# A change to a kernel

A Trainium2 kernel in raw Bass. Each change is traced through the code before it is run; then its result is given, and at the end why.

## The inputs

From the reference program:

~~~python
kernel_name = 'mk_conv_seq_d4_conv_nhwc96_r2_2deded'
~~~

The reference program's inputs, by name, type and shape:

~~~text
x: float32 [8, 64, 64, 48]
L0_conv_w_qkv: float32 [48, 144]
L0_conv_b_qkv: float32 [144]
L0_conv_w_ln: float32 [48, 48]
L0_conv_b_ln: float32 [48]
L0_conv_bn_gamma: float32 [48]
L0_conv_bn_beta: float32 [48]
L0_conv_bn_mean: float32 [48]
L0_conv_bn_var: float32 [48]
L0_conv_w1: float32 [1, 1, 96, 96]
L0_conv_b1: float32 [96]
L0_conv_w2: float32 [3, 3, 96, 96]
L0_conv_b2: float32 [96]
L0_conv_w3: float32 [1, 1, 96, 48]
L0_conv_b3: float32 [48]
L1_conv_dw_kernel: float32 [3, 3, 1, 48]
L1_conv_dw_bias: float32 [48]
L1_conv_pw_kernel: float32 [1, 1, 48, 48]
L1_conv_pw_bias: float32 [48]
L1_conv_gamma: float32 [48]
L1_conv_beta: float32 [48]
L1_conv_moving_mean: float32 [48]
L1_conv_moving_var: float32 [48]
L2_conv_Wr: float32 [48, 4]
L2_conv_br: float32 [4]
L2_conv_Wpw: float32 [4, 48, 192]
L2_conv_bpw: float32 [4, 192]
L2_conv_Wdw: float32 [4, 3, 3, 192]
L2_conv_bdw: float32 [4, 192]
L2_conv_Wpwl: float32 [4, 192, 48]
L2_conv_bpwl: float32 [4, 48]
L2_conv_g1: float32 [192]
L2_conv_b1: float32 [192]
L2_conv_m1: float32 [192]
L2_conv_v1: float32 [192]
L2_conv_g2: float32 [192]
L2_conv_b2: float32 [192]
L2_conv_m2: float32 [192]
L2_conv_v2: float32 [192]
L2_conv_g3: float32 [48]
L2_conv_b3: float32 [48]
L2_conv_m3: float32 [48]
L2_conv_v3: float32 [48]
L3_conv_dw_kernel: float32 [3, 3, 1, 48]
L3_conv_dw_bias: float32 [48]
L3_conv_pw_kernel: float32 [1, 1, 48, 48]
L3_conv_pw_bias: float32 [48]
L3_conv_gamma: float32 [48]
L3_conv_beta: float32 [48]
L3_conv_moving_mean: float32 [48]
L3_conv_moving_var: float32 [48]
~~~

## The kernel

This version passes the check below. Parts that the changes do not touch are left out, as marked.

~~~python
from contextlib import ExitStack
import concourse.bass as bass
from concourse import mybir
F32 = mybir.dt.float32
F32R = mybir.dt.float32r
ALU = mybir.AluOpType
ACT = mybir.ActivationFunctionType
AX = mybir.AxisListType
IMAGES, H, W, C = 8, 64, 64, 48
C2 = 2 * C
TOKENS = H * W
PAIRS = H // 2
HALF = TOKENS // 2
STEP = 2
RUN = PAIRS // STEP
EXPERTS = 4
# ... lines 17 to 19 left out
TAPS = 9
WP = W + 2
BANK = 512
# ... lines 23 to 29 stand in the diff
BN_EPS = 1e-3
SLOPE = 0.2
# ... lines 32 to 41 left out
Y_ALL = Y_B3 + 1
E_BOTTOM, E_OTHER, E_ALL = M1, M1 + M2, M1 + 3 * M2
SPARE = ODD_AT - C
APART = C2 - 2 * SPARE
# ... lines 46 to 52 stand in the diff
    def __init__(self, banks, readers, first_free=False):
        assert len(readers) % 2 == 0
        self.banks, self.readers, self.first_free = banks, readers, first_free
    def bank(self, k):
        return self.banks[k % 2]
    def take(self, pe, image, k):
        sem, each, nth = self.readers[k - 2]
        if k >= 2:
            pe.wait_ge(sem, image * each + nth)
        elif not self.first_free and (not isinstance(image, int) or image > 0):
            pe.wait_ge(sem, image * each)
        return self.banks[k % 2]
# ... lines 65 to 68 left out
        self.engine, self.image, self.k = engine, image, 0
# ... lines 70 to 75 left out
def columns(ap, offset, dims):
    return bass.AP(ap.tensor, ap.offset + offset, [list(ap.ap[0])] + [list(d) for d in dims])
# ... lines 78 to 80 left out
def conv_chain_kernel(nc, a, out):
    ctx = ExitStack()
    with ctx:
        def sb(name, shape, dt=F32):
            return ctx.enter_context(nc.sbuf_tensor(name, shape, dt))
# ... lines 86 to 89 left out
        col0 = sb("col0", [P2, Z_ROWS])
# ... lines 91 to 97 stand in the diff
        invm, shiftm = sb("invm", [128, 2, 2]), sb("shiftm", [128, 2, 2])
        inv0 = sb("inv0", [C + 1, 1])
# ... lines 100 to 106 stand in the diff
        b2s = sb("b2s", [C2, 1])
        wt_h, wt_l = ({n: sb(f"wt_{part}{n}", [128, 5, P2], F32R) for n in (L1, L3)} for part in "hl")
        conv_bias = sb("conv_bias", [P2, 2])
        wpw = sb("wpw", [C2, EXPERTS, M])
        wr, br = sb("wr", [P2, EXPERTS]), sb("br", [128, EXPERTS])
# ... lines 112 to 136 stand in the diff
        y1_h, y1_h_again = (y1_parts[0:C2, part, :, :] for part in range(2))
        y2 = [t[0:C2, 0:2, :].rearrange("p a n -> p (a n)") for t in (xq, y1)]
# ... lines 139 to 146 left out
        dwa = sb("dwa", [128, H, W])
        dwb = sb("dwb", [128, PAIRS, W])
# ... lines 149 to 154 stand in the diff
        def scratch(partitions, width):
            at = scratch_used[0]
# ... lines 157 to 160 left out
        wqkv, wln, w1a, w1b = scratch(C + 1, 3 * C), scratch(C, C), scratch(C, C2), scratch(C2 + 1, C2)
        bn_fold = scratch(C + 1, P2 + 1)
        wv_t, p1, p1b = scratch(C, C + 1), scratch(C, C2 + 1), scratch(C, C2 + 1)
# ... lines 164 to 171 left out
        banks = [ctx.enter_context(nc.psum_tensor(f"bank{n}", [128, BANK], F32)) for n in range(8)]
# ... lines 173 to 175 left out
        cleared, masks_ready = sem("cleared"), sem("masks_ready")
        prep_pe, prep_dve, prep_act = (sem(n) for n in ("prep_pe", "prep_dve", "prep_act"))
        x_loaded = sem("x_loaded")
        xt_done, qk_done, g_done, m2_done, xqt_done = (sem(n) for n in ("xt_done", "qk_done", "g_done", "m2_done", "xqt_done"))
        conv1_done, conv2_done, w3_done, l1_done = (sem(n) for n in ("conv1_done", "conv2_done", "w3_done", "l1_done"))
        rw_done, expand_done, project_done, l3_done, outt_done = (sem(n) for n in ("rw_done", "expand_done", "project_done", "l3_done", "outt_done"))
        xcm_ready, squared, q4_ready, root_q, root_k = (sem(n) for n in ("xcm_ready", "squared", "q4_ready", "root_q", "root_k"))
        norm_q, norm_k = sem("norm_q"), sem("norm_k")
        u_ready, q_scaled, k_scaled = sem("u_ready"), sem("q_scaled"), sem("k_scaled")
        gs_ready, gt_done = sem("gs_ready"), sem("gt_done")
        gt_ready, w1_ready = sem("gt_ready"), sem("w1_ready")
        xq_ready, y1_slope, y1_max, y1h_ready, y1l_ready, y1l_last = (
            sem(n) for n in ("xq_ready", "y1_slope", "y1_max", "y1h_ready", "y1l_ready", "y1l_last"))
# ... lines 189 to 192 left out
        tap1_ready, edge_cleared, y1l_edges = sem("tap1_ready"), sem("edge_cleared"), sem("y1l_edges")
        apart_copied, shifts_copied = ([sem(f"{n}_copied{p}") for p in range(PIECES)] for n in ("apart", "shifts"))
        diag_ready, taps_done = sem("diag_ready"), sem("taps_done")
        h1b_ready, h1a_ready, h2_ready = (sem(n) for n in ("h1b_ready", "h1a_ready", "h2_ready"))
        v3_ready, ah3_ready, al3_ready = (sem(n) for n in ("v3_ready", "ah3_ready", "al3_ready"))
        sync_waits = sem("sync_waits")
        outc_ready, ot_ready, stored = sem("outc_ready"), sem("ot_ready"), sem("stored")
        attn_chain, attn2_chain = Chain(sem("attn_chain"), 7), Chain(sem("attn2_chain"), 2)
        weight_chain = Chain(sem("weight_chain"), 11)
        rk_ready, mean_sum, pc_ready = sem("rk_ready"), sem("mean_sum"), sem("pc_ready")
        project_weight_chain = Chain(sem("project_weight_chain"), 4)
        tap_step, x2_read = sem("tap_step"), sem("x2_read")
        one_placed, xt_loaded = sem("one_placed"), sem("xt_loaded")
        A_XT, A_QK, A_G, A_M2, A_XQ = 0, 4, 8, 9, 10
# ... lines 207 to 213 stand in the diff
                      + [(rwz_ready, 1, 1), (h1b_ready, 6, 2)]
                      + [(h1b_ready, 6, n + 3) for n in range(4)] + [(h1a_ready, 8, n + 1) for n in range(8)])
# ... lines 216 to 228 stand in the diff
        OTHER_UNITS = PAIRS // UNIT_ROWS
        UNITS = OTHER_UNITS + H // UNIT_ROWS
# ... lines 231 to 261 left out
        LAST = IMAGES - 1
# ... lines 263 to 265 left out
        tok_flat = tok[:, :, :, :].rearrange("p i b c -> p (i b c)")
        tap_diag = tok_flat[:, 0:TAPS * 128]
        dyn_last = tok_flat[:, TAPS * 128:TAPS * 128 + Y_ALL]
        ot_apart = tok_flat[:, RUN * TOK:RUN * TOK + 2 * RUN * C]
        def dyn_of(image):
            return dyn_last if image is LAST else dyn[:, :]
        def outc_of(image):
            return xcm[0:P2, :] if image is LAST - 1 else outc
        def ot_of(image):
            return ot_apart if image is LAST - 1 else ot
# ... lines 276 to 309 left out
        for par in range(2):
# ... lines 311 to 325 left out
        for r0, rows, src in ((U_BPW, EXPERTS, a["L2_conv_bpw"]), (U_BDW, EXPERTS, a["L2_conv_bdw"]),
                              (U_WDW, EXPERTS * TAPS, a["L2_conv_Wdw"].rearrange("e h w m -> (e h w) m"))):
            load(tab192[r0:r0 + rows, :], src)
        cleared_tiles = [w1b, tab96, w3p, pw[L1], pw[L3], wr]
        def y1_tokens(k):
            return y1[:, k % Y1_BUFFERS, :].rearrange("p (j w) -> p j w", w=W)
# ... lines 332 to 339 stand in the diff
            if not isinstance(value, int) or value > 0:
                engine.wait_ge(semaphore, value)
# ... lines 342 to 348 stand in the diff
            for n, tile in enumerate(cleared_tiles):
                nc.vector.memset(tile[:], 0.0).then_inc(cleared, 1)
            steps = [0]
            def step(instruction, name=None):
                instruction.then_inc(prep_dve, 1)
                steps[0] += 1
                dve.wait_ge(prep_dve, steps[0])
                if name is not None:
                    marks[name] = steps[0]
            step(nc.vector.memset(inv0[:], 1.0))
# ... lines 359 to 367 stand in the diff
                step(nc.vector.tensor_tensor(inv, inv, gamma, ALU.mult))
                step(nc.vector.tensor_tensor(shift, inv, mean, ALU.mult))
                step(nc.vector.tensor_tensor(shift, beta, shift, ALU.subtract))
            dve.wait_ge(prep_pe, 1)
# ... lines 372 to 379 left out
            for at in (C, P2):
# ... lines 381 to 387 stand in the diff
            step(nc.vector.tensor_reduce(qk_mean[:, :], qk, axis=AX.X, op=ALU.add))
# ... lines 389 to 391 left out
            dve.wait_ge(prep_pe, 4)
            step(nc.vector.tensor_copy(p1[:, 0:C], banks[4][0:C, 0:C]))
            step(nc.vector.tensor_copy(p1[:, C:C + 1], banks[4][0:C, C:C + 1]))
            step(nc.vector.tensor_copy(p1b[:, C:C2], banks[4][0:C, 0:C]))
# ... lines 396 to 402 stand in the diff
                w2_src = w2_f.rearrange("p (t o) -> p t o", t=TAPS)
# ... lines 404 to 420 left out
                step(nc.vector.tensor_copy(colm[:, :, :], banks[6][:, 0:2 * 64].rearrange("p (c u) -> p c u", c=2)[:, :, 0:U_ROWS]), "columns")
# ... lines 422 to 471 left out
                step(nc.vector.memset(h1a[:, :, 0:WP:WP - 1], 0.0))
# ... lines 473 to 488 stand in the diff
            def norms_of_q(image):
                dve.wait_ge(q4_ready, image + 1)
# ... lines 491 to 496 left out
            def norms_end(image):
                attn2_chain.begin(dve, image)
# ... lines 499 to 506 stand in the diff
                dve.wait_ge(g_done, 2 * image + 2)
                for at in (0, ODD_AT):
# ... lines 509 to 528 stand in the diff
                    chosen = range(done, done + steps_at[place])[steps]
# ... lines 530 to 563 left out
            def h1b_rows(f, n):
                par, g = n % 2, n // 2
                r0 = 1 + 2 * ROWS * g + par
                dve.wait_ge(expand_done, 13 * f + n + 2)
                nc.vector.tensor_scalar(h1b[:, r0:r0 + 2 * ROWS - 1:2, 1:W + 1],
                                        ring_b.bank(B_E + n)[:, :].rearrange("p (j w) -> p j w", w=W),
                                        dyn_of(f)[:, Y_B1 + 1:Y_B1 + 2], 0.0, ALU.add, ALU.max).then_inc(h1b_ready, 1)
            def conv1_out(image, f):
                if image is not None:
                    after(dve, l3_done, PCHUNKS * (image - 1))
# ... lines 574 to 587 stand in the diff
                    dve.wait_ge(y1_max, CHUNKS * image + CHUNKS)
                    dve.wait_ge(y1h_ready, CHUNKS * image + CHUNKS)
                    nc.vector.tensor_tensor(y1_view(y1_l, CHUNKS - 1), y1_tokens(CHUNKS - 1),
                                            y1_view(y1_h, CHUNKS - 1).bitcast(F32), ALU.subtract).then_inc(y1l_last, 1)
# ... lines 592 to 633 left out
            def mean_out(f):
# ... lines 635 to 637 left out
                nc.vector.scalar_tensor_tensor(out=mean_b[:, :], in0=ones[0:P2, :], scalar=mean[:, 0:1], in1=ones[0:P2, :],
                                               op0=ALU.mult, op1=ALU.mult).then_inc(mean_ready, 1)
            def route(f):
                dve.wait_ge(rw_done, f + 1)
                nc.vector.scalar_tensor_tensor(out=rwz[:, :], in0=ring_b.bank(B_RW)[:, 0:EXPERTS], scalar=1.0 / TOKENS, in1=br[:, :],
                                               op0=ALU.mult, op1=ALU.add).then_inc(rwz_ready, 1)
            def mix(chain, dst, src):
                chain(nc.vector.tensor_scalar(dst, src[:, 0, :], rw[0:dst.shape[0], 0:1], None, ALU.mult))
                for e in range(1, EXPERTS):
                    chain(nc.vector.scalar_tensor_tensor(out=dst, in0=src[:, e, :], scalar=rw[0:dst.shape[0], e:e + 1],
                                                         in1=dst, op0=ALU.mult, op1=ALU.add))
            def mix_weights(f):
                weight_chain.begin(dve, f)
                dve.wait_ge(rw_ready, f + 1)
                weight_chain(nc.vector.tensor_tensor(prod[:, :, :], lin[:, :, :], columns(rw[:, :], 0, [[0, Y_ALL], [1, EXPERTS]]), ALU.mult))
                weight_chain(nc.vector.tensor_reduce(dyn_of(f), prod[:, :, :], axis=AX.X, op=ALU.add))
                weight_chain(nc.vector.tensor_tensor(dyn_of(f), dyn_of(f), lin_const[:, :], ALU.add))
                mix(weight_chain, wk[:, :], wpw[:, :, :])
# ... lines 656 to 660 left out
                weight_chain.end()
            def mix_project(f):
                project_weight_chain.begin(dve, f)
                mix(project_weight_chain, pk[:, :, :].rearrange("p c f -> p (c f)"),
                    wpl[:, :, :, :].rearrange("p e c f -> p e (c f)"))
                project_weight_chain.end()
            def project_weights():
                nc.vector.tensor_copy(pc[:, 0, :], pk[:, 0, :]).then_inc(pc_ready, 1)
                for half in range(2):
                    nc.vector.tensor_scalar(pc[:, 1 + half, :], pk[:, 1, :], mask_half[:, half:half + 1], None, ALU.mult)\
                        .then_inc(pc_ready, 1)
            def iteration(f, attn, back):
# ... lines 673 to 679 stand in the diff
# ... lines 680 to 714 left out
                else:
                    route(f)
                    mix_weights(f)
                    mix_project(f)
                    project_weights()
                    norms_of_q(attn)
                    sums_apart(attn)
                    norms_end(attn)
                    sums_out(attn)
# ... lines 724 to 728 left out
                conv1_weights(attn)
                h1b_rows(f, 1)
                if back is None:
                    mix_project(f)
                    project_weights()
                conv1_out(attn, f)
            def last_iteration(f, back):
                conv2_out(f, back)
# ... lines 737 to 761 left out
                for n in range(1, 4):
                    h1b_rows(f, n)
                mix_project(f)
                dve.wait_ge(project_done, 2 * PCHUNKS * f)
                project_weights()
                dve.wait_ge(h1b_ready, H1B_WRITES * (f + 1))
                third, fourth = LAST_STEPS.index((4, 5)), LAST_STEPS.index((4, 8))
                depthwise_last(slice(0, third))
# ... lines 770 to 798 left out
        def x_rows(image):
# ... lines 800 to 810 stand in the diff
            below, above = slice(r0 + 2, r0 + rows + 2), slice(r0, r0 + rows)
            here, behind = slice(r0, r0 + rows), slice(r0 + 1, r0 + rows + 1)
            own, dst = a_parts[n][:, :, :, :].bitcast(F32), b_parts.bitcast(F32)
            for to, frm in ((own[C:ODD_AT, :, behind, :], own[0:SPARE, :, below, :]),
# ... lines 815 to 817 left out
                to, frm = (t.rearrange("p a h w -> p a (h w)") for t in (to, frm))
                sp.dma_start(to, frm).then_inc(b_copied[n][m], 16)
            for to, frm in ((dst[APART:APART + rest, :, here, :], own[2 * SPARE:C, :, below, :]),
                            (dst[APART + rest:128, :, here, :], own[ODD_AT:P2, :, above, :])):
                to, frm = (t.rearrange("p a h w -> p a (h w)") for t in (to, frm))
# ... lines 823 to 855 left out
        def store(sp, image, chunks=range(4), steps=range(STEP)):
# ... lines 857 to 865 left out
        def beside_l1(sp, f, quarters):
            for m in quarters:
                chunks = min(m + 2, PCHUNKS)
                wait(sp, ah1_ready, PCHUNKS * f + chunks)
                wait(sp, al1_ready, PCHUNKS * f + chunks)
                wait(sp, conv2_done, CHUNKS * f + m + 2)
                copy_beside(sp, L1, m)
        def beside_l3(sp, b, l1_images, quarters=range(PCHUNKS)):
# ... lines 874 to 880 left out
        def _(sp):
# ... lines 882 to 896 left out
            for n in (L1, L3):
                for src, tile in zip(wt_beside[n], (wt_h[n], wt_l[n])):
                    dst = tile[:, :, :].bitcast(F32)
                    rest = C - 2 * SPARE
                    for to, frm in ((dst[C:ODD_AT, 0:3, :], src[0:SPARE, :, :]), (dst[P2:128, 0:3, :], src[SPARE:2 * SPARE, :, :]),
# ... lines 902 to 904 left out
                        sp.dma_start(to, frm).then_inc(wt_placed, 16)
# ... lines 906 to 913 stand in the diff
# ... lines 914 to 932 left out
            sp.wait_ge(stored, 16 * STORES * (IMAGES + 1))
        @block.gpsimd
        def _(pool):
            nc.gpsimd.memset(ident[:, :], 0.0).then_inc(masks_ready, 1)
            nc.gpsimd.memset(gram_mask[:, :], 0.0).then_inc(masks_ready, 1)
# ... lines 938 to 945 stand in the diff
                    pool.wait_ge(y1h_ready, CHUNKS * image + k + 1)
                    pool.wait_ge(y1_max, CHUNKS * image + k + 1)
# ... lines 948 to 960 left out
        def _(pe):
            def transpose_x(image, chunks):
                for n in chunks:
                    if n == 0:
                        pe.wait_ge(xt_loaded, 16 * XT_LOADS * (image + 1))
                        after(pe, one_placed, image)
# ... lines 967 to 977 stand in the diff
            nc.tensor.matmul(banks[2][0:P2 + 1, 0:3 * C], bn_fold[:, :], wqkv[:, :], start=True, stop=True).then_inc(prep_pe, 1)
            nc.tensor.matmul(banks[3][0:C, 0:C + 1], wqkv[:, 2 * C:3 * C], bn_fold[:, ODD_AT:], start=True, stop=True).then_inc(prep_pe, 1)
# ... lines 980 to 982 left out
            nc.tensor.matmul(banks[4][0:C, 0:C + 1], wln[:, :], wv_t[:, :], start=True, stop=True).then_inc(prep_pe, 1)
# ... lines 984 to 994 stand in the diff
                    nc.tensor.matmul(banks[6][half * M2:(half + 1) * M2, 64:64 + U_ROWS], tab192[:, M1:M],
                                     ident[0:U_ROWS, 0:U_ROWS], start=True, stop=True).then_inc(prep_pe, 1)
            def prepare_biases():
                pe.wait_ge(prep_dve, marks["columns"])
                for n, (layer, t) in enumerate(((L1, T_DWB1), (L3, T_DWB3))):
                    nc.tensor.matmul(banks[7][0:P2, 64 + n:65 + n], pw[layer][0:C, :], col96[0:C, t:t + 1],
                                     start=True, stop=True).then_inc(prep_pe, 1)
            def attention_scores(image, rounds):
                for r in rounds:
# ... lines 1004 to 1011 left out
                    for m in range(4):
                        i = 4 * r + m
                        for par, rows in enumerate((slice(0, ODD_AT), slice(ODD_AT, P2 + 1))):
                            last = nc.tensor.matmul(score_bank(2 * r + par)[:, m * C2:(m + 1) * C2],
# ... lines 1016 to 1018 left out
            def attention_sums(image, runs):
                bank = ring_a.bank(A_G)
                if runs.start == 0:
                    ring_a.take(pe, image, A_G)
                    pe.wait_ge(k_scaled, image + 1)
                    pe.wait_ge(x_loaded, 16 * X_LOADS * (image + 1))
                for i in runs:
                    for par, at in enumerate((0, ODD_AT)):
                        last = nc.tensor.matmul(bank[at:at + C, 0:SUMS], token(par, i, K_AT, C), token(par, i, X_AT, SUMS),
                                                start=i == 0, stop=i == RUN - 1)
                        if i == RUN - 1:
# ... lines 1030 to 1065 stand in the diff
                    bank = ring_c.take(pe, image, C_2 + k)
                    piece = min((k + 1) // 2, PIECES - 1)
                    def pixels(kh, kw):
# ... lines 1069 to 1078 left out
                    for kh in range(3):
                        rows, cols = pixels(kh, 0)
                        last = nc.tensor.matmul(bank[0:C2, :], w2_row[:, kh, :], y1_l[:, rows, cols], start=False, stop=kh == 2)
# ... lines 1082 to 1127 left out
            def expand(image, n):
                bank = ring_b.take(pe, image, B_E + n)
                par, g = n % 2, (n if n < 4 else n - 4) // 2
                parts = (((E_OTHER, g), (E_BOTTOM, g + 2)) if n < 4 else ((0, g),))
                for part, (at, g) in enumerate(parts):
                    last = expand_rows(bank[:, :], at, par, slice(g * ROWS, (g + 1) * ROWS), part == 0, part == len(parts) - 1)
                last.then_inc(expand_done, 1)
# ... lines 1135 to 1266 left out
                iteration(f, f + 1, f - 1)
# ... lines 1268 to 1273 stand in the diff
            def x_out(image, chunks):
# ... lines 1275 to 1278 left out
            def scores_out(image, groups):
# ... lines 1280 to 1291 stand in the diff
            def root_of_k(image):
# ... lines 1293 to 1319 stand in the diff
                _, dst, c, _ = unit(n)
                if n == OTHER_UNITS:
# ... lines 1322 to 1327 stand in the diff
                taps, dst, c = last_unit(n)
                nc.scalar.activation(dst, taps[0], ACT.Identity, bias=dyn_last[:, Y_DWB + c:Y_DWB + c + 1],
                                     scale=dyn_last[:, Y_DW + c * TAPS:Y_DW + c * TAPS + 1]).then_inc(tap1_ready, 1)
# ... lines 1331 to 1410 left out
            def h1a_rows(f, n):
                par, g = n % 2, (n - 4) // 2
                r0 = 1 + 2 * ROWS * g + par
                act.wait_ge(expand_done, 13 * f + n + 2)
                nc.scalar.activation(h1a[:, r0:r0 + 2 * ROWS - 1:2, 1:W + 1],
                                     ring_b.bank(B_E + n)[:, :].rearrange("p (j w) -> p j w", w=W), ACT.Relu,
                                     bias=dyn_of(f)[:, Y_B1:Y_B1 + 1]).then_inc(h1a_ready, 1)
# ... lines 1418 to 1536 left out
~~~

## The check

Each version is built for the chip and then run in the instruction-level simulator with its race detector on. The run must end, and the outputs must be finite and agree with the reference within bounds. A version can fail by a data race, a semaphore race, a deadlock, NaN or inf, wrong values, a read of memory that it has not written, or a refusal by the build. The simulator fills memory that was never written with NaN and refuses most reads of bytes that still belong to an earlier tile.

## Change 1, to the kernel above

~~~diff
--- before.py
+++ after.py
@@ -23,7 +23,7 @@
 CHUNKS = TOKENS // BANK
 PCHUNKS = HALF // BANK
 ROWS = BANK // W
-Q_AT, X_AT, ONE_AT, K_AT, TOK = 0, C, 2 * C, 2 * C + 1, 3 * C + 1
+X_AT, ONE_AT, K_AT, TOK = 0, C, C + 1, 2 * C + 1
 ODD_AT = 64
 P2 = ODD_AT + C
 SUMS = 2 * C + 1
@@ -46,7 +46,7 @@
 B_COPIES, WT_COPIES, X2_COPIES = 6, 24, 8
 THIRD = C2 // 3
 W2_LOADS = 6
-X_LOADS, XT_LOADS, STORES = STEP, 2 * STEP, 2 * STEP
+X_LOADS, XT_LOADS, STORES = 2 * STEP, 2 * STEP, 2 * STEP
 Y1_BUFFERS = 3
 PIECES = 4
 class Ring:
@@ -91,7 +91,7 @@
         b2c = sb("b2c", [C2, 1])
         ident = sb("ident", [128, 128])
         ones = sb("ones", [128, 128])
-        gram_mask = sb("gram_mask", [SUMS, C])
+        gram_mask = sb("gram_mask", [SUMS, P2])
         pick = sb("pick", [C2, P2], F32R)
         mask_half = sb("mask_half", [128, 2])
         inv96, shift96 = sb("inv96", [P2, 4]), sb("shift96", [P2, 4])
@@ -100,7 +100,7 @@
         qk_mean = sb("qk_mean", [P2 + 1, 2])
         qkw = sb("qkw", [P2 + 1, C2])
         wva_aug = sb("wva_aug", [SUMS, C2])
-        w1_cur = sb("w1_cur", [C2 + 1, C2])
+        w1_q, w1_x = sb("w1_q", [P2, C2]), sb("w1_x", [P2 + 1, C2])
         w2_h, w2_l = sb("w2_h", [128, TAPS, C2], F32R), sb("w2_l", [128, TAPS, C2], F32R)
         w2_row = sb("w2_row", [C2, 3, C2], F32R)
         w3p = sb("w3p", [C2, ODD_AT])
@@ -112,25 +112,23 @@
         wpl = sb("wpl", [128, EXPERTS, 2, C])
         lin, lin_const = sb("lin", [128, Y_ALL, EXPERTS]), sb("lin_const", [128, Y_ALL])
         s1, s2, u, r = (sb(n, [128, k, 2 * RUN]) for n, k in (("s1", 2), ("s2", 1), ("u", 2), ("r", 1)))
-        twin = sb("twin", [P2, C])
-        gt, gm = sb("gt", [SUMS, C]), sb("gm", [SUMS, C])
-        rk = sb("rk", [C, 1])
+        twin = sb("twin", [P2, P2])
+        rk = sb("rk", [P2, 1])
+        gs = sb("gs", [P2, SUMS])
         msum, mean = sb("msum", [P2, PCHUNKS]), sb("mean", [P2, 1])
         rwz, rw = sb("rwz", [128, EXPERTS]), sb("rw", [128, EXPERTS])
         dyn = sb("dyn", [128, Y_ALL])
         routed = sb("routed", [P2, M])
         wk, mean_b = routed[0:C2, :], routed[:, 0:128]
-        gs = sb("gs", [P2, SUMS])
         ew_h, ew_l = (sb(n, [C2, E_ALL], F32R) for n in ("ew_h", "ew_l"))
-        mixed = sb("mixed", [128, 2 * C])
-        pk = mixed[:, :].rearrange("p (c f) -> p c f", c=2)
-        prod = mixed[:, 0:Y_ALL * EXPERTS].rearrange("p (y e) -> p y e", e=EXPERTS)
         pc = sb("pc", [128, 3, C])
         with nc.sbuf_tensor("y1_low", [128, (H + 2) * WP], F32R) as y1_low:
             y1_l = y1_low[0:C2, :].rearrange("p (h w) -> p h w", w=WP)
         tok = sb("tok", [128, RUN, 2, TOK])
+        q2 = sb("q2", [128, RUN, P2])
         xcm = sb("xcm", [P2 + 1, RUN * 128])
-        xq = sb("xq", [C2 + 1, 2, BANK])
+        xq = sb("xq", [P2, 2, BANK])
+        gt, gm = xq[0:SUMS, 0, 0:P2], xq[0:SUMS, 0, 128:128 + P2]
         y1_buffers = sb("y1", [P2, Y1_BUFFERS, BANK])
         y1, x2_m = y1_buffers[0:C2, :, :], y1_buffers[:, :, :]
         y1_parts = sb("y1_parts", [128, 2, H + 2, WP], F32R)
@@ -149,6 +147,9 @@
         dwa_flat, dwb_flat = dwa[:, :, :].rearrange("p h w -> p (h w)"), dwb[:, :, :].rearrange("p h w -> p (h w)")
         outc = dwa_flat[0:P2, HALF:2 * HALF]
         q4 = dwa_flat[:, 0:2 * RUN * C]
+        mixed = dwa_flat[:, 2 * RUN * C:2 * RUN * C + 2 * C]
+        pk = mixed.rearrange("p (c f) -> p c f", c=2)
+        prod = mixed[:, 0:Y_ALL * EXPERTS].rearrange("p (y e) -> p y e", e=EXPERTS)
         ot = dwb_flat[:, 0:2 * RUN * C]
         h1a_flat = h1a[:, :, :].rearrange("p h w -> p (h w)")
         scratch_used = [0]
@@ -207,7 +208,7 @@
         ring_a = Ring(banks[0:2], [(xcm_ready, 4, n + 1) for n in range(4)]
                       + [(squared, 16, 2 * n + 2) for n in (2, 3, 6, 7)]
                       + [(gt_ready, 2, 2), (w1_ready, 1, 1)]
-                      + [(xq_ready, CHUNKS, n + 1) for n in range(CHUNKS)])
+                      + [(xq_ready, PCHUNKS, n + 1) for n in range(PCHUNKS)])
         B_W3, B_L1, B_RW, B_HALO, B_E = 0, (4, 5, 6, 7), 8, 9, 10
         ring_b = Ring(banks[2:4], [(v_ready, PCHUNKS, n + 1) for n in range(PCHUNKS)]
                       + [(x2_ready, PCHUNKS, n + 1) for n in range(PCHUNKS)]
@@ -216,13 +217,15 @@
         def score_bank(n):
             r, par = n // 2, n % 2
             return banks[4 + par] if r % 2 == 0 else ring_a.bank(A_QK + r - 1 + par)
-        C_1, C_2 = 0, 8
-        ring_c = Ring(banks[4:6], [(y1_max, CHUNKS, n + 1) for n in range(CHUNKS)]
+        C_1, C_2 = 0, 2
+        ring_c = Ring(banks[4:6], [(y1_max, CHUNKS, n + 1) for n in (4, 5)]
                       + [(y2_ready, CHUNKS, n + 1) for n in range(CHUNKS)])
         D_P, D_L3, D_OUT = 0, {0: 4, 2: 6}, (5, 7, 8, 9)
         ring_d = Ring(banks[6:8], [(ah3_ready, PCHUNKS, n + 1) for n in range(PCHUNKS)]
                       + [(outc_ready, PCHUNKS, 1), (ot_ready, 4, 1), (outc_ready, PCHUNKS, 3),
                          (ot_ready, 4, 2), (ot_ready, 4, 3), (ot_ready, 4, 4)], first_free=True)
+        def conv1_bank(k):
+            return banks[4 + 2 * (k // 2 % 2) + k % 2]
         def l3_bank(m):
             return banks[4 + m // 2] if m % 2 else ring_d.bank(D_L3[m])
         UNIT_ROWS = 2 * ROWS
@@ -332,8 +335,14 @@
         def y1_view(tile, k):
             r0 = 1 + 2 * ROWS * (k // 2) + k % 2
             return tile[:, r0:r0 + 2 * ROWS - 1:2, 1:W + 1]
-        def tokens(at, outer=()):
-            return columns(tok[:, :, :, :], at, [*outer, [TOK, 2 * RUN], [1, C]])
+        def tokens(at):
+            return columns(tok[:, :, :, :], at, [[2 * TOK, RUN], [TOK, 2], [1, C]])
+        def queries():
+            return columns(q2[:, :, :], 0, [[P2, RUN], [ODD_AT, 2], [1, C]])
+        def by_token(tile, at):
+            return tile[:, at, :].rearrange("p (i b) -> p i b", b=2)
+        def each_channel(tile, at):
+            return columns(tile[:, at, :], 0, [[2, RUN], [1, 2], [0, C]])
         def token(par, i, at, n):
             return tok[:, i, par, at:at + n]
         def after(engine, semaphore, value):
@@ -342,7 +351,7 @@
         marks = {}
         H1B_WRITES, H1A_WRITES = 6, 8
         POOL_CHUNKS = CHUNKS - 1
-        expand_beside = {7: (), 8: (9, 10, 11), **{k: (k + 2,) for k in range(7)}}
+        expand_beside = ((2,), (3, 4), (5, 6), (7, 8), (9, 10, 11))
         block = ctx.enter_context(nc.Block())
         @block.vector
         def _(dve):
@@ -359,9 +368,9 @@
             for tile in (p1, p1b, bn_fold, col0, gs, twin):
                 step(nc.vector.memset(tile[:], 0.0))
             step(nc.vector.memset(tok[:, :, :, ONE_AT], 1.0))
-            step(nc.vector.memset(tok[:, :, 1, X_AT - SPARE:X_AT], 1.0))
+            step(nc.vector.memset(q2[:, :, C:ODD_AT], 1.0))
+            step(nc.vector.memset(w1_x[:, :], 0.0))
             step(nc.vector.memset(xcm[C2:P2 + 1, :], 1.0))
-            step(nc.vector.memset(xq[C2:C2 + 1, :, :], 1.0))
             step(nc.vector.memset(ones[:], 1.0))
             def fold_norm(inv, shift, gamma, mean, beta):
                 step(nc.vector.reciprocal(inv, inv))
@@ -381,7 +390,8 @@
                 step(nc.vector.tensor_copy(bn_fold[:, at:at + 1], ident[0:C + 1, C:C + 1]))
                 step(nc.vector.tensor_copy(bn_fold[0:C, at:at + 1], shift96[0:C, L0:L0 + 1]), "bn_fold")
             for at in (0, ODD_AT):
-                step(nc.vector.tensor_copy(twin[at:at + C, :], ident[at:at + C, at:at + C]))
+                for to in (0, ODD_AT):
+                    step(nc.vector.tensor_copy(twin[at:at + C, to:to + C], ident[at:at + C, at:at + C]))
             dve.wait_ge(prep_pe, 3)
             step(nc.vector.tensor_copy(wv_t[:, :], banks[3][0:C, 0:C + 1]), "wv_t")
             qk = banks[2][0:P2 + 1, 0:C2].rearrange("p (s c) -> p s c", s=2)
@@ -396,7 +406,8 @@
             step(nc.vector.tensor_tensor(p1b[:, C2:C2 + 1], banks[4][0:C, C:C + 1], col0[0:C, Z_BLN:Z_BLN + 1], ALU.add), "p1")
             dve.wait_ge(prep_pe, 6)
             step(nc.vector.tensor_copy(wva_aug[:, :], banks[5][0:SUMS, 0:C2]))
-            step(nc.vector.tensor_copy(w1_cur[:, :], banks[6][0:C2 + 1, 0:C2]))
+            for at in (0, ODD_AT):
+                step(nc.vector.tensor_copy(w1_x[at:at + C + 1, :], banks[6][at:at + C + 1, 0:C2]))
             step(nc.vector.tensor_scalar(b2s[:, :], b2c[:, :], SLOPE, None, ALU.mult), "attention")
             def prepare_conv2():
                 dve.wait_ge(w2_loaded, 16 * W2_LOADS)
@@ -473,16 +484,16 @@
             def norms_begin(image):
                 attn_chain.begin(dve, image)
                 dve.wait_ge(squared, 16 * image + 16)
-                attn_chain(nc.vector.tensor_reduce(s1[:, 1, :], tokens(K_AT), axis=AX.X, op=ALU.add))
+                attn_chain(nc.vector.tensor_reduce(by_token(s1, 1), tokens(K_AT), axis=AX.X, op=ALU.add))
                 attn_chain(nc.vector.tensor_scalar_add(s1[:, 1, :], s1[:, 1, :], 1e-7))
             def factors_of_k():
                 nc.vector.reciprocal(u[:, 1, :], s1[:, 1, :]).then_inc(u_ready, 1)
             def scale_k(image):
                 dve.wait_ge(u_ready, 2 * image + 1)
                 k = tokens(K_AT)
-                nc.vector.tensor_tensor(k, k, columns(u[:, :, :], 2 * RUN, [[1, 2 * RUN], [0, C]]), ALU.mult).then_inc(k_scaled, 1)
+                nc.vector.tensor_tensor(k, k, each_channel(u, 1), ALU.mult).then_inc(k_scaled, 1)
             def squares_of_q():
-                attn_chain(nc.vector.tensor_reduce(s1[:, 0, :], tokens(Q_AT), axis=AX.X, op=ALU.add))
+                attn_chain(nc.vector.tensor_reduce(by_token(s1, 0), queries(), axis=AX.X, op=ALU.add))
             def factors_of_q():
                 attn_chain(nc.vector.tensor_scalar_add(s1[:, 0, :], s1[:, 0, :], 1e-7))
                 nc.vector.reciprocal(u[:, 0, :], s1[:, 0, :]).then_inc(u_ready, 1)
@@ -499,8 +510,8 @@
                 dve.wait_ge(root_q, image + 1)
                 attn2_chain(nc.vector.reciprocal(r[:, 0, :], s2[:, 0, :]))
                 attn2_chain(nc.vector.tensor_tensor(r[:, 0, :], r[:, 0, :], u[:, 0, :], ALU.mult))
-                q = tokens(Q_AT)
-                nc.vector.tensor_tensor(q, q, columns(r[:, :, :], 0, [[1, 2 * RUN], [0, C]]), ALU.mult).then_inc(q_scaled, 1)
+                q = queries()
+                nc.vector.tensor_tensor(q, q, each_channel(r, 0), ALU.mult).then_inc(q_scaled, 1)
                 attn2_chain.end()
             def sums_apart(image):
                 bank = ring_a.bank(A_G)
@@ -509,20 +520,20 @@
                     nc.vector.tensor_copy(gs[at:at + C, :], bank[at:at + C, 0:SUMS]).then_inc(gs_ready, 1)
             def sums_out(image):
                 bank = ring_a.bank(A_G)
-                both_parities = bank[0:SUMS, 128:128 + C]
+                both_parities = bank[0:SUMS, 128:128 + P2]
                 dve.wait_ge(gt_done, image + 1)
                 nc.vector.tensor_copy(gt[:, :], both_parities).then_inc(gt_ready, 1)
                 nc.vector.tensor_tensor(gm[:, :], both_parities, gram_mask[:, :], ALU.mult).then_inc(gt_ready, 1)
             def norm_of_k(image):
                 bank = ring_a.bank(A_M2)
                 dve.wait_ge(m2_done, image + 1)
-                nc.vector.tensor_scalar_max(rk[:, :], bank[0:C, C2:C2 + 1], 1e-12).then_inc(norm_k, 1)
+                nc.vector.tensor_scalar_max(rk[:, :], bank[0:P2, C2:C2 + 1], 1e-12).then_inc(norm_k, 1)
             def conv1_weights(image):
                 bank = ring_a.bank(A_M2)
                 dve.wait_ge(root_k, image + 1)
                 nc.vector.reciprocal(rk[:, :], rk[:, :]).then_inc(rk_ready, 1)
                 dve.wait_ge(rk_ready, image + 1)
-                nc.vector.tensor_scalar(w1_cur[0:C, :], bank[0:C, 0:C2], rk[:, 0:1], None, ALU.mult).then_inc(w1_ready, 1)
+                nc.vector.tensor_scalar(w1_q[:, :], bank[0:P2, 0:C2], rk[:, 0:1], None, ALU.mult).then_inc(w1_ready, 1)
             def depthwise_at(image, place, steps=slice(None)):
                 if image is not None:
                     done = sum(steps_at[:place])
@@ -574,14 +585,13 @@
                     after(dve, x2_copied, 16 * X2_COPIES * image)
                     nc.vector.memset(y1_parts[APART:C2, 0, 1:H + 1, 0:WP:WP - 1].bitcast(F32), 0.0).then_inc(edge_cleared, 1)
                 for k in range(CHUNKS + 1):
-                    for n in expand_beside[k] if f is not None else ():
-                        if n < 4:
-                            h1b_rows(f, n)
+                    for n in ({0: (2,), 1: (3,)}.get(k, ()) if f is not None else ()):
+                        h1b_rows(f, n)
                     if k < 1 or image is None:
                         continue
                     depthwise_at(f, BY_CONV1 + k - 1)
                     dve.wait_ge(y1_slope, CHUNKS * image + k)
-                    bank, buffer = ring_c.bank(C_1 + k - 1)[0:C2, :], (k - 1) % Y1_BUFFERS
+                    bank, buffer = conv1_bank(k - 1)[0:C2, :], (k - 1) % Y1_BUFFERS
                     nc.vector.tensor_tensor(y1_view(y1_h, k - 1), bank.rearrange("p (j w) -> p j w", w=W), y1_tokens(k - 1), ALU.max).then_inc(y1h_ready, 1)
                     nc.vector.tensor_tensor(y1[:, buffer, :], bank, y1[:, buffer, :], ALU.max).then_inc(y1_max, 1)
                 if image is not None:
@@ -673,7 +683,7 @@
                 conv2_out(f, back)
                 if attn is not None:
                     nc.vector.memset(tok[:, :, :, ONE_AT], 1.0)
-                    nc.vector.memset(tok[:, :, 1, X_AT - SPARE:X_AT], 1.0).then_inc(one_placed, 1)
+                    nc.vector.memset(q2[:, :, C:ODD_AT], 1.0).then_inc(one_placed, 1)
                 depthwise_at(back, BY_PROJECT)
                 w3_out(f, PCHUNKS - 1)
                 depthwise_at(back, BY_PROJECT + 1)
@@ -800,11 +810,17 @@
             return a["x"][image].rearrange("(i j b) w c -> b j w i c", j=STEP, b=2)
         def load_x(sp, image):
             src = x_rows(image)
+            for par in range(2):
+                for j in range(STEP):
+                    dst = columns(tok[j * W:(j + 1) * W, :, :, :], par * TOK + X_AT, [[2 * TOK, RUN], [1, C]])
+                    sp.dma_start(dst, src[par, j]).then_inc(x_loaded, 16)
+        def load_xt(sp, image):
+            src = x_rows(image)
             wait(sp, conv2_done, CHUNKS * image)
-            for at, of, landed in ((TOK + X_AT - ODD_AT, 0, xt_loaded), (TOK + X_AT, 1, xt_loaded), (X_AT, 0, x_loaded)):
+            for par in range(2):
                 for j in range(STEP):
-                    dst = columns(tok[j * W:(j + 1) * W, :, :, :], at, [[2 * TOK, RUN], [1, C]])
-                    sp.dma_start(dst, src[of, j]).then_inc(landed, 16)
+                    dst = q2[j * W:(j + 1) * W, :, par * ODD_AT:par * ODD_AT + C]
+                    sp.dma_start(dst, src[par, j]).then_inc(xt_loaded, 16)
         def copy_beside(sp, n, m):
             r0, rows = m * ROWS, ROWS
             rest = C - 2 * SPARE
@@ -906,8 +922,10 @@
             def iteration(f, attn, back):
                 beside_l1(sp, f, (0, 1))
                 if attn is not None:
+                    load_xt(sp, attn)
+                beside_l1(sp, f, (2, 3))
+                if attn is not None:
                     load_x(sp, attn)
-                beside_l1(sp, f, (2, 3))
                 if back is not None:
                     beside_l3(sp, back, f + 1, (0,))
                 copy_x2(sp, f, 0)
@@ -938,8 +956,10 @@
             pool.wait_ge(masks_ready, 2)
             nc.gpsimd.affine_select(out=ident[:, :], in_=ident[:, :], compare_op=ALU.not_equal, fill=1.0,
                                     base=0, pattern=[[-1, 128]], channel_multiplier=1).then_inc(masks_ready, 1)
-            nc.gpsimd.affine_select(out=gram_mask[:, :], in_=gram_mask[:, :], compare_op=ALU.not_equal, fill=1.0,
-                                    base=-(C + 1), pattern=[[-1, C]], channel_multiplier=1).then_inc(masks_ready, 1)
+            for at in (0, ODD_AT):
+                half = gram_mask[:, at:at + C]
+                nc.gpsimd.affine_select(out=half, in_=half, compare_op=ALU.not_equal, fill=1.0,
+                                        base=-(C + 1), pattern=[[-1, C]], channel_multiplier=1).then_inc(masks_ready, 1)
             def split_y1(image):
                 zeros = y1_l.bitcast(F32)
                 for k in range(POOL_CHUNKS):
@@ -967,11 +987,10 @@
                     bank = ring_a.take(pe, image, A_XT + n)
                     for m in range(4):
                         i = 4 * n + m
-                        both_rows = columns(tok[:, :, :, :], (2 * i + 1) * TOK + X_AT - ODD_AT, [[1, P2]])
-                        last = nc.tensor.transpose(bank[0:P2, m * 128:(m + 1) * 128], both_rows, ident[:, :])
+                        last = nc.tensor.transpose(bank[0:P2, m * 128:(m + 1) * 128], q2[:, i, :], ident[:, :])
                     last.then_inc(xt_done, 1)
             pe.wait_ge(norm_loaded, 16 * NORM_LOADS)
-            pe.wait_ge(masks_ready, 4)
+            pe.wait_ge(masks_ready, 5)
             nc.tensor.matmul(banks[0][ODD_AT:P2, 0:Z_ROWS], tab0[:, :], ident[0:Z_ROWS, 0:Z_ROWS], start=True, stop=True)
             nc.tensor.matmul(banks[0][0:C, 0:Z_ROWS], tab0[:, :], ident[0:Z_ROWS, 0:Z_ROWS], start=True, stop=True).then_inc(prep_pe, 1)
             pe.wait_ge(prep_dve, marks["bn_fold"])
@@ -984,11 +1003,15 @@
             transpose_x(0, (2, 3))
             pe.wait_ge(prep_dve, marks["p1"])
             nc.tensor.matmul(banks[5][0:SUMS, 0:C2], p1[:, :], w1a[:, :], start=True, stop=True).then_inc(prep_pe, 1)
-            nc.tensor.matmul(banks[6][0:C2 + 1, 0:C2], p1b[:, :], w1a[:, :], start=True, stop=False)
-            nc.tensor.matmul(banks[6][0:C2 + 1, 0:C2], ident[0:C2 + 1, 0:C2 + 1], w1b[:, :], start=False, stop=True).then_inc(prep_pe, 1)
+            for at in (0, ODD_AT):
+                rows = banks[6][at:at + C + 1, 0:C2]
+                nc.tensor.matmul(rows, p1b[:, C:C2 + 1], w1a[:, :], start=True, stop=False)
+                last = nc.tensor.matmul(rows, ident[0:C2 + 1, C:C2 + 1], w1b[:, :], start=False, stop=True)
+            last.then_inc(prep_pe, 1)
             pe.wait_ge(prep_dve, marks["attention"])
             def prepare_columns():
                 pe.wait_ge(loaded, 16 * len(loads))
+                pe.wait_ge(y1_max, CHUNKS)
                 nc.tensor.transpose(banks[7][0:P2, 0:T_ROWS], tab96[:, :], ident[0:T_ROWS, 0:T_ROWS]).then_inc(prep_pe, 1)
                 nc.tensor.transpose(banks[6][:, 0:U_ROWS], tab192[:, 0:M1], ident[0:U_ROWS, 0:U_ROWS]).then_inc(prep_pe, 1)
                 for half in range(2):
@@ -1030,36 +1053,50 @@
                             last.then_inc(g_done, 1)
             def attention_gather(image):
                 pe.wait_ge(gs_ready, 2 * image + 2)
-                nc.tensor.matmul(ring_a.bank(A_G)[0:SUMS, 128:128 + C], gs[:, :], twin[:, :], start=True, stop=True).then_inc(gt_done, 1)
+                nc.tensor.matmul(ring_a.bank(A_G)[0:SUMS, 128:128 + P2], gs[:, :], twin[:, :], start=True, stop=True).then_inc(gt_done, 1)
             def attention_weights(image, back):
                 bank = ring_a.take(pe, image, A_M2)
                 if back is not None:
                     pe.wait_ge(outc_ready, PCHUNKS * back + 1)
                 pe.wait_ge(gt_ready, 2 * image + 2)
-                nc.tensor.matmul(bank[0:C, 0:C2], gt[:, :], wva_aug[:, :], start=True, stop=True)
-                nc.tensor.matmul(bank[0:C, C2:C2 + 1], gm[:, :], ones[0:SUMS, 0:1], start=True, stop=True).then_inc(m2_done, 1)
+                nc.tensor.matmul(bank[0:P2, 0:C2], gt[:, :], wva_aug[:, :], start=True, stop=True)
+                nc.tensor.matmul(bank[0:P2, C2:C2 + 1], gm[:, :], ones[0:SUMS, 0:1], start=True, stop=True).then_inc(m2_done, 1)
             def conv1(image, f):
-                for k in range(CHUNKS + 1):
-                    if image is not None and k < CHUNKS:
-                        if k == 0:
+                for j in range(PCHUNKS + 1):
+                    units = expand_beside[j] if f is not None else ()
+                    if j < PCHUNKS:
+                        if j == 0:
                             pe.wait_ge(q_scaled, image + 1)
-                        par, i0 = k % 2, 4 * (k // 2)
-                        bank = ring_a.take(pe, image, A_XQ + k)
+                        bank = ring_a.take(pe, image, A_XQ + j)
                         for m in range(4):
-                            last = nc.tensor.transpose(bank[0:C2, m * 128:(m + 1) * 128],
-                                                       token(par, i0 + m, Q_AT, C2), ident[:, :])
+                            last = nc.tensor.transpose(bank[0:P2, m * 128:(m + 1) * 128], q2[:, 4 * j + m, :], ident[:, :])
                         last.then_inc(xqt_done, 1)
-                    if image is not None and k > 0:
-                        if k == 1:
-                            pe.wait_ge(w1_ready, image + 1)
-                        bank = ring_c.take(pe, image, C_1 + k - 1)
-                        if f is not None and k <= 2:
-                            after(pe, outc_ready, PCHUNKS * (f - 1) + 2 * k)
-                        pe.wait_ge(xq_ready, CHUNKS * image + k)
-                        nc.tensor.matmul(bank[0:C2, :], w1_cur[:, :], xq[:, (k - 1) % 2, :], start=True, stop=True)\
-                            .then_inc(conv1_done, 1)
-                    for n in expand_beside[k] if f is not None else ():
+                    for n in units[:1]:
                         expand(f, n)
+                    if j > 0:
+                        conv1_pair(image, f, j - 1)
+                    for n in units[1:]:
+                        expand(f, n)
+            def conv1_pair(image, f, j):
+                if j == 0:
+                    pe.wait_ge(w1_ready, image + 1)
+                    for par in range(2):
+                        ring_c.take(pe, image, C_1 + par)
+                    if f is not None:
+                        after(pe, outc_ready, PCHUNKS * f)
+                elif j == 1:
+                    if f is not None:
+                        after(pe, ot_ready, 4 * f)
+                else:
+                    pe.wait_ge(y1_max, CHUNKS * image + 2 * (j - 1))
+                pe.wait_ge(xq_ready, PCHUNKS * image + j + 1)
+                pixels = slice(j * BANK, (j + 1) * BANK)
+                for par, at in enumerate((0, ODD_AT)):
+                    nc.tensor.matmul(conv1_bank(2 * j + par)[0:C2, :], w1_q[at:at + C, :], xq[at:at + C, j % 2, :],
+                                     start=True, stop=False)
+                for par, at in enumerate((0, ODD_AT)):
+                    nc.tensor.matmul(conv1_bank(2 * j + par)[0:C2, :], w1_x[at:at + C + 1, :], xcm[at:at + C + 1, pixels],
+                                     start=False, stop=True).then_inc(conv1_done, 1)
             def conv2(image, first=False):
                 pe.wait_ge(edge_cleared, image + 1)
                 for k in range(CHUNKS):
@@ -1268,6 +1305,7 @@
             last_iteration(LAST, LAST - 1)
         @block.scalar
         def _(act):
+            load_xt(act, 0)
             load_x(act, 0)
             act.wait_ge(prep_dve, marks["variance"])
             nc.scalar.activation(inv96[0:C, L0:L0 + 1], inv96[0:C, L0:L0 + 1], ACT.Sqrt).then_inc(prep_act, 1)
@@ -1280,12 +1318,12 @@
                 for n in groups:
                     act.wait_ge(qk_done, 8 * image + n + 1)
                     src = score_bank(n)[:, 0:4 * C2].rearrange("p (m s c) -> p m s c", m=4, s=2)
-                    for s, at in enumerate((Q_AT, K_AT)):
-                        dst = columns(tok[:, :, :, :], (8 * (n // 2) + n % 2) * TOK + at, [[2 * TOK, 4], [1, C]])
+                    par, i0 = n % 2, 4 * (n // 2)
+                    for s, dst in enumerate((q2[:, i0:i0 + 4, par * ODD_AT:par * ODD_AT + C], tok[:, i0:i0 + 4, par, K_AT:K_AT + C])):
                         nc.scalar.activation(dst, src[:, :, s, :], ACT.Square).then_inc(squared, 1)
             def fourth_powers(image):
                 act.wait_ge(squared, 16 * image + 16)
-                nc.scalar.activation(q4.rearrange("p (n c) -> p n c", c=C), tokens(Q_AT), ACT.Square).then_inc(q4_ready, 1)
+                nc.scalar.activation(q4.rearrange("p (i b c) -> p i b c", b=2, c=C), queries(), ACT.Square).then_inc(q4_ready, 1)
             def root_of_q(image):
                 act.wait_ge(norm_q, image + 1)
                 nc.scalar.activation(s2[:, 0, :], s2[:, 0, :], ACT.Sqrt).then_inc(root_q, 1)
@@ -1293,27 +1331,29 @@
                 act.wait_ge(norm_k, image + 1)
                 nc.scalar.activation(rk[:, :], rk[:, :], ACT.Sqrt, scale=float(TOKENS)).then_inc(root_k, 1)
             def conv1_slope(image, f):
-                for k in range(CHUNKS + 1):
-                    if image is not None and k < CHUNKS:
-                        act.wait_ge(xqt_done, CHUNKS * image + k + 1)
-                        if k >= 2:
-                            act.wait_ge(conv1_done, CHUNKS * image + k - 1)
-                        nc.scalar.activation(xq[0:C2, k % 2, :], ring_a.bank(A_XQ + k)[0:C2, :], ACT.Copy).then_inc(xq_ready, 1)
-                    if k == CHUNKS and f is not None:
+                for j in range(PCHUNKS + 1):
+                    units = expand_beside[j] if f is not None else ()
+                    if j < PCHUNKS:
+                        act.wait_ge(xqt_done, PCHUNKS * image + j + 1)
+                        if j >= 2:
+                            act.wait_ge(conv1_done, CHUNKS * image + 2 * (j - 1))
+                        nc.scalar.activation(xq[:, j % 2, :], ring_a.bank(A_XQ + j)[0:P2, :], ACT.Copy).then_inc(xq_ready, 1)
+                    elif f is not None:
                         after(act, stored, 16 * STORES * f)
                         act.wait_ge(h1b_ready, H1B_WRITES * (f + 1))
                         first_tap(f, 0)
-                    if image is not None and k > 0:
+                    for n in units[:1]:
+                        if n >= 4:
+                            h1a_rows(f, n)
+                    for k in (2 * j - 1, 2 * j) if j > 0 else ():
                         act.wait_ge(conv1_done, CHUNKS * image + k)
-                        if k == CHUNKS and f is not None:
-                            h1a_rows(f, expand_beside[k][0])
                         if k > Y1_BUFFERS:
                             act.wait_ge(y1l_ready, POOL_CHUNKS * image + k - Y1_BUFFERS)
                         else:
                             after(act, y1l_last, image)
-                        nc.scalar.activation(y1[:, (k - 1) % Y1_BUFFERS, :], ring_c.bank(C_1 + k - 1)[0:C2, :], ACT.Copy, scale=SLOPE)\
+                        nc.scalar.activation(y1[:, (k - 1) % Y1_BUFFERS, :], conv1_bank(k - 1)[0:C2, :], ACT.Copy, scale=SLOPE)\
                             .then_inc(y1_slope, 1)
-                    for n in expand_beside[k][k == CHUNKS:] if f is not None else ():
+                    for n in units[1:]:
                         if n >= 4:
                             h1a_rows(f, n)
             def first_tap(image, n):
@@ -1322,6 +1362,8 @@
                     act.wait_ge(h1a_ready, H1A_WRITES * (image + 1))
                 if n == 1:
                     act.wait_ge(h1b_ready, H1B_WRITES * (image + 1))
+                if n == OTHER_UNITS + 1:
+                    act.wait_ge(pc_ready, 3 * (image + 1))
                 nc.scalar.activation(dst, tap_input(n, 0), ACT.Identity, bias=dyn[:, Y_DWB + c:Y_DWB + c + 1],
                                      scale=dyn[:, Y_DW + c * TAPS:Y_DW + c * TAPS + 1]).then_inc(tap1_ready, 1)
             def last_first_tap(n):
~~~

### Trace

1. Hunks in order.
- Constants: Q_AT goes. X_AT, ONE_AT, K_AT, TOK = 0, 48, 49, 97.
- X_LOADS goes from 2 to 4.
- gram_mask becomes [97,112]. w1_cur splits into w1_q [112,96] and w1_x [113,96].
- twin becomes [112,112] and rk [112,1]. gt and gm move into xq, mixed into dwa. q2 [128,16,112] is new.
- ring_a ends with 4 xq readers and ring_c starts with two y1_max readers. conv1_bank uses banks 4 to 7.
- Views queries, by_token, each_channel are added; expand_beside is regrouped.
- Vector: memsets, twin and w1_x copies, norms, q scaling, sums, w1_q, conv1_out.
- Sync: load_x is split with load_xt. Pool: two selects, so masks_ready is 5.
- PE: transposes read q2; prep in bank 6 has two halves; prepare_columns waits on y1_max; conv1 goes by pairs.
- ACT: scores_out, fourth_powers, conv1_slope, and a pc_ready wait in first_tap.

2. Sizes. tok per partition is 16*2*97 = 3104 elements. `ot_apart` ends at 16*97 + 1536 = 3088, inside. dyn_last starts at 1152, and Y_ALL is at most 24 because prod fits in 96 columns, so it ends by 1176, below 1552. Growth is 7168 - 6144 for q2 against tok, 256 each for twin and gram_mask, 384 for the second w1 tile, less 384 for gt and gm and 384 for mixed. That is about 1.1 KiB; the total cannot be formed.

3. Is every byte of q2 written before the transposes? Columns 0:48 and 64:112 come from load_xt, two parities times two halves, 4 DMAs, and PE waits for `16 * XT_LOADS * (image + 1)`, 64 for image 0. Columns 48:64 come from the memset, placed before "bn_fold", with one_placed for later images. All 112 columns are covered. x_loaded gets 4 increments of 16, equal to the new X_LOADS.

4. Does scores_out overwrite x in q2 too early? It writes q2 at i0 = 4*(n//2). For n=0 that is i=0..3, read only by transpose chunk 0, whose data pass through xcm into those scores; the last, n=7, writes i=12..15, of chunk 3. qk_done follows on PE, whose matmuls complete in order. The next image's load_xt waits `conv2_done, CHUNKS * image`, after the conv1 that reads q2. load_x follows load_xt on the same issuing engine, so its tok columns were released by then.

5. Operand shapes. `queries()` is [[112,16],[64,2],[1,48]] and each_channel is [[2,16],[1,2],[0,48]], three free dimensions each. The Trainium skill names the tensor-tensor layout as three 3-D patterns, and these fit it. Both inputs start in quadrant 0. The reduce output by_token is [16,2], matching.

6. The attention algebra. gs.T @ twin gives [97,112], with the parity sum at columns 0:48 and 64:112 and zeros between, since twin is cleared first. gram_mask puts its one at row 49+c in each half, where k sits after x and one. m2 rows 48:64 are zero; rk there is max(0,1e-12), so sqrt and reciprocal stay finite and w1_q holds zeros. Pool makes 2 memsets plus 3 selects = 5, the number PE waits for, and Vector inherits it through prep_pe 1.

7. The weights for x. p1b[:, 48:97] and ident[0:97, 48:97] yield old rows 48..96 as rows 0..48 of each half, bias in row 48. w1_x row 48 meets xcm row 48, a transposed one; row 112 meets the one from the `xcm[C2:P2 + 1, :]` memset. Outputs start at partitions 0 and 64, in separate quadrants, so the first_mm of one half spares the other. The last matmul gives the single prep_pe increment, keeping the count 6.

8. gt and gm in xq slot 0. Vector writes them after gt_done, later on PE than the previous conv1 and than w3's use of xq as y2. PE reads them after gt_ready. ACT overwrites slot 0 only after xqt_done, given after q_scaled; the call order of attention_weights and conv1 is left out, though pair 0 needs w1_ready, which follows m2.

9. Banks in conv1. Pair j=0 writes banks 4 and 5, j=1 writes 6 and 7, j=2 writes 4 and 5 after y1_max + 2, j=3 writes 6 and 7 after + 4. Those cover chunks 0,1 and 2,3. L3's users of banks 4 to 7 are released by outc_ready 4f and ot_ready 4f. Rows 0.. always feed the even bank and rows 64.. the odd one, so two row tiles do not share a bank. conv2 takes C_2=2 and 3, readers y1_max 5 and 6: chunk 4 was the last in bank 4, chunk 5 in bank 5.

10. ring_d has first_free=True, so is chunk 7 in bank 7 read before the next projection? Vector emits y1l_last after waiting for y1_max 8; conv2 needs that last y1_l chunk, and projection comes later on PE. The wait itself is left out.

11. Queue order. At j=1 PE does XQ1 (after w1_ready), expand 3, pair 0, expand 4. Vector does h1b_rows 2 and 3 before chunk 1. At j=2, expand 5 needs h1b of 3, and expand 6 needs h1a 4, which ACT does after slopes 1 and 2, both served by pair 0. At j=4, expand 9 needs h1a 7 (ACT, start of j=3), pair 3 needs y1_max 4, expand 10 needs h1a 8 after slopes 5 and 6, and expand 11 needs h1a 9 after first_tap 0. No cycle appears.

12. `pe.wait_ge(y1_max, CHUNKS)` in prepare_columns: this hangs if it is called before conv1 of image 0, or if Vector waits for the columns before its conv1_out. The calls are left out. Without the wait, banks 6 and 7 would clash, so it is needed.

13. mixed in dwa, columns 1536:1632. q4 ends at 1536 and outc starts at 2048, so neither overlaps. Unit 3 of dwa covers 1024:2048, and first_tap waits `pc_ready, 3 * (image + 1)` there, after pk is read. Could prod or pk land while projection of `back` still reads dwa? In the middle iterations Vector goes through route(f), behind rw_done. In last_iteration, `mix_project(f)` stands before `dve.wait_ge(project_done, 2 * PCHUNKS * f)`. If a part of the projection of back that reads these columns is still running on PE there, this is a race. The preceding h1b_rows(f, 3) waits for expand_done 13f+5, so projection is finished if PE issues it before those expands; that PE order, and the waits before last_first_tap, are left out. The suspicion stays open.

14. Weighing. No printed line yields a certain fault: counts, banks, shapes and ring indices agree. The riskiest new access is the write of pk and prod into dwa; first_tap's pc_ready wait closes it in normal iterations, and in the last one only PE order behind expand_done can. Second is the y1_max wait of prepare_columns. The forecast is a pass, with a data race on dwa as the main alternative.

Verdict before the run: it passes the check (chance of passing: 60 in 100).

### Result

The version failed with a data race.

~~~text
RaceCondition: Single-core race (core 0)
WRITE(dwa) without proper synchronization with prior op READ(dwa) which is DVE instruction #1184, but this WRITE is only synchronized with DVE instructions through #1179.
Prior Instruction I-1247 : DVE TensorCopy wait:S[project_done]>=56 out=[dt.float32@pc_set:[[144, 128], [1, 48]]] in=[dt.float32@dwa_set+1536:[[4096, 128], [1, 48]]]  update:S[pc_ready]++1
Current Instruction I-4869 : ACT Activation wait:S[h1a_ready]>=64 out=[dt.float32@dwa_set+1024:[[4096, 128], [1, 1024]]] in=[dt.float32@h1a_set+1056:[[4356, 128], [66, 16], [1, 64]], dt.float32@tok_set+1170:[[3104, 128], [1, 1]], dt.float32@tok_set+1152:[[3104, 128], [1, 1]], 0] func=ActivationFunctionType.Identity  update:S[tap1_ready]++1
~~~

## Trying a fix

ACT writes dwa+1024, 1024 columns, while DVE #1184 reads dwa+1536; ACT is ordered only behind DVE #1179. The read is the first copy in `project_weights`, pk[:, 0, :] into pc. Change 1 moved `mixed`, and with it pk, to columns 1536:1632 of dwa. The write's scale and bias at tok+1152 and tok+1170 belong to dyn_last with c = 0, so it comes from `last_first_tap`. Its h1a_ready wait orders no read of pk. `first_tap` received a pc_ready wait; this twin did not. Step 13 doubted the projection's reads and left the waits here open. A repair can hold ACT until all three reads of pk are done: pc_ready at 3 * IMAGES. Placed before the dwa taps only, it leaves the dwb taps free.

~~~diff
--- before.py
+++ after.py
@@ -1369,4 +1369,6 @@
             def last_first_tap(n):
                 taps, dst, c = last_unit(n)
+                if c == 0:
+                    act.wait_ge(pc_ready, 3 * (LAST + 1))
                 nc.scalar.activation(dst, taps[0], ACT.Identity, bias=dyn_last[:, Y_DWB + c:Y_DWB + c + 1],
                                      scale=dyn_last[:, Y_DW + c * TAPS:Y_DW + c * TAPS + 1]).then_inc(tap1_ready, 1)
~~~

Each image gives pc_ready three increments, so 24 marks the last read of pk and also covers the four mixing writes before it. Vector reaches `project_weights` ahead of its first `depthwise_last`, so a cycle would need ACT work that the previous image's projection still awaits; the h1a_ready wait makes that unlikely. The left-out ACT order and a hidden race between the early `mix_project` and the projection remain the risks. A pass is the likelier outcome. Chance of passing: 80 in 100.

The patched version passed the check.

The run confirms that a `pc_ready` wait before the last image's `dwa` taps closes the race and brings no deadlock; the patched version was not run on a chip. It cures the fault and keeps the change. "It leaves the dwb taps free" is false for any `dwb` tap queued behind it on ACT; whether there is one stands in lines left out. That `c == 0` means every `dwa` tap is a guess at `last_unit`. Moving the last image's `mixed` out of `dwa` would be another place.

## Why change 1 failed

A write must be ordered, directly or through other waits, after another engine's last read of the same bytes; a count that the writing engine raises for its own work cannot supply that order. The rule comes from the message; the Trainium skill's architecture page says engines run independently and unsynchronised access to the same memory is a real hazard. In the earlier passing kernel `mixed` was a tile of its own, so the tap had nothing to overwrite. A chip could be harmed: `pc` could take tap values as project weights (not run).

The trace in hindsight. Step 13 reached the right buffer and the last iteration, but asked about the wrong pair: whether `pk` lands while projection of `back` still reads `dwa`. It named `last_first_tap` only to say that the waits before it are left out, and did not ask whether its write waits for Vector's read of `pk`. The body of `last_first_tap` is printed, and it had nothing between `taps, dst, c = last_unit(n)` and the activation. That asymmetry with `first_tap`, beside `project_weights()` reading the moved `pk`, was the visible sign.

Step 14 then said that in the last iteration "only PE order behind expand_done can" close the access. That is false: PE order can release Vector's write of `pk`, but it cannot make ACT's later write wait for Vector's read.

The pair suspected in step 13 is not in the message. The patched version still mixes `pk` into `dwa` before the `project_done` wait, and it passed, so the check found no race there.

To carry over. When a scratch view moves into a buffer that another engine later overwrites, list every function that writes that buffer, including the special one for the last image, and check that each write that overlaps the scratch's bytes is ordered, directly or through other waits, after the scratch's last read.
